# A change to a kernel

A Trainium2 kernel in Tile. Each change is traced through the code before it is run; then its result is given, and at the end why.

## The inputs

From the reference program:

~~~python
kernel_name = 'mk_seq_preln_d2_jaxref_r8_d6b3ec'
~~~

The reference program's inputs, by name, type and shape:

~~~text
L0_attn_x: float32 [2, 1024, 128]
L0_attn_Wq: float32 [16, 64, 128]
L0_attn_bq: float32 [16, 64]
L0_attn_Wk: float32 [16, 64, 128]
L0_attn_bk: float32 [16, 64]
L0_attn_Wv: float32 [16, 64, 128]
L0_attn_bv: float32 [16, 64]
L0_attn_proj: float32 [1024, 128]
L0_ffn_W: float32 [128, 128]
L0_ffn_Wp: float32 [32, 128]
L0_ffn_bp: float32 [32]
L0_ffn_sim: float32 [32, 4]
L0_ffn_temp: float32 [1]
L0_ffn_Wd0: float32 [1, 128]
L0_ffn_Wu0: float32 [128, 1]
L0_ffn_Wd1: float32 [2, 128]
L0_ffn_Wu1: float32 [128, 2]
L0_ffn_Wd2: float32 [4, 128]
L0_ffn_Wu2: float32 [128, 4]
L0_ffn_Wd3: float32 [8, 128]
L0_ffn_Wu3: float32 [128, 8]
L1_attn_W_k: float32 [128, 128]
L1_attn_W_v: float32 [128, 128]
L1_attn_W_o: float32 [128, 128]
L1_ffn_Wr1: float32 [128, 32]
L1_ffn_br1: float32 [32]
L1_ffn_Wr2: float32 [32, 8]
L1_ffn_br2: float32 [8]
L1_ffn_Ws1: float32 [128, 512]
L1_ffn_bs1: float32 [512]
L1_ffn_Ws2: float32 [512, 128]
L1_ffn_bs2: float32 [128]
L1_ffn_We1: float32 [8, 128, 512]
L1_ffn_be1: float32 [8, 512]
L1_ffn_We2: float32 [8, 512, 128]
L1_ffn_be2: float32 [8, 128]
~~~

## The kernel

This version passes the check below. Parts that the changes do not touch are left out, as marked.

~~~python
import math
from contextlib import ExitStack, contextmanager
import concourse.bass as bass
import concourse.tile as tile
from concourse import mybir
from concourse.masks import make_identity
from concourse._compat import with_exitstack
FP = mybir.dt.float32
AF = mybir.ActivationFunctionType
ALU = mybir.AluOpType
AX = mybir.AxisListType
P = 128
EPS = 1e-5
NEG = -1e30
@with_exitstack
def two_layers(ctx: ExitStack, tc: tile.TileContext, a: dict, out: bass.AP):
    nc = tc.nc
    V, S, G, T = nc.vector, nc.scalar, nc.gpsimd, nc.tensor
    B, SEQ, D = a["L0_attn_x"].shape
    H, DH, _ = a["L0_attn_Wq"].shape
    NC = H * DH // P
    NB = SEQ // P
    NT = B * NB
    TOK = B * SEQ
    NG = TOK // 512
    ranks = [a[f"L0_ffn_Wd{i}"].shape[0] for i in range(4)]
    roff = [sum(ranks[:i]) for i in range(4)]
    NR = sum(ranks)
    NP = a["L0_ffn_Wp"].shape[0]
    H1, DK = 16, 8
    NE, _, I = a["L1_ffn_We1"].shape
    NF = I // P
    NH = a["L1_ffn_Wr1"].shape[1]
    const = ctx.enter_context(tc.tile_pool(name="const", bufs=1))
    xnp = ctx.enter_context(tc.tile_pool(name="xnp", bufs=2))
    work = ctx.enter_context(tc.tile_pool(name="work", bufs=3))
    small = ctx.enter_context(tc.tile_pool(name="small", bufs=4))
    banks = {}
    @contextmanager
    def dealt(waits="pool", **tags):
        assert sum(n * size for n, size in tags.values()) == 8
        with tc.tile_pool(name="ps", bufs=1, space=bass.MemoryType.PSUM, reuse_waits=waits) as pool:
            banks.update(pool=pool, tags=tags)
            yield
    def bank(tag):
        n, size = banks["tags"][tag]
        return banks["pool"].tile([P, size, 512], FP, tag=tag, name=f"{tag}p", bufs=n)
    def big():
        return bank("big")
    def tr():
        return bank("tr").rearrange("p o (j q) -> p (o j) q", q=P)
    def acc():
        return bank("acc").rearrange("p o (j q) -> p (o j) q", q=P)
    def mm(o, lhsT, rhs, start=True, stop=True):
        T.matmul(o, lhsT=lhsT, rhs=rhs, start=start, stop=stop)
    def bcast(ap, axis, shape):
        return ap.unsqueeze(axis).to_broadcast(list(shape))
    x = const.tile([P, NT, D], FP, name="x")
    xin = a["L0_attn_x"].rearrange("b (n p) e -> p (b n) e", p=P)
# ... lines 60 to 62 left out
    ident = const.tile([P, P], FP, name="ident")
    make_identity(nc, ident)
    NS = (2 * SEQ + NE * (P - 1)) // P
    dram = ctx.enter_context(tc.tile_pool(name="dram", bufs=1, space=bass.MemoryType.DRAM))
    rows = [dram.tile([SEQ, D], FP, name=f"rows{b}") for b in range(B)]
    given = [dram.tile([NS * P, D], FP, name=f"given{b}") for b in range(B)]
    def rsqrt_parts(y, v, least, op):
        c = small.tile(list(v.shape), FP, tag="rsq", name="rsq")
        def bound():
            V.tensor_scalar(c, v, least, None, op)
        def guess():
            S.activation(y, c, AF.Ln)
            S.activation(y, y, AF.Exp, scale=-0.5)
        def refine():
            V.tensor_tensor(c, c, y, ALU.mult)
            V.tensor_tensor(c, c, y, ALU.mult)
            V.tensor_scalar(c, c, -0.5, 1.5, ALU.mult, ALU.add)
            V.tensor_tensor(y, y, c, ALU.mult)
        return bound, guess, refine
    def rsqrt(*of):
        for part in rsqrt_parts(*of):
            part()
    def layernorm_T():
        xnT = xnp.tile([P, TOK], FP, tag="xnT", name="xnT")
        for g in range(NG):
            mv = small.tile([P, 4, 2], FP, tag="mv", name="mv")
            for j in range(4):
                st = small.tile([P, V.BN_STATS_DIM], FP, tag="st", name="st")
                V.bn_stats(st, x[:, 4 * g + j, :])
                V.bn_aggr(mv[:, j, :], st)
            rstd = small.tile([P, 4], FP, tag="rstd", name="rstd")
            rsqrt(rstd, mv[:, :, 1], EPS, ALU.add)
            t = tr()
            for j in range(4):
                xn = work.tile([P, D], FP, tag="xn", name="xn")
# ... lines 98 to 101 left out
                T.transpose(t[:, j, :], xn, ident)
            V.tensor_copy(xnT[:, bass.ts(g, 512)], t.rearrange("p j q -> p (j q)"))
        return xnT
    def transposed(dst, src):
        n, m = src.shape
        t = tr()
        T.transpose(t[:m, 0, :n], src, ident[:n, :n])
        V.tensor_copy(dst, t[:m, 0, :n])
    wkT = const.tile([P, D], FP, name="wkT")
    m2 = const.tile([P, D], FP, name="m2")
    iota = const.tile([P, 1, NE], FP, name="iota")
    for e in range(NE):
        G.memset(iota[:, :, e : e + 1], float(NE - e))
    wr1 = const.tile([P, NH], FP, name="wr1")
    br1 = const.tile([NH, 1], FP, name="br1")
    wr2 = const.tile([NH, NE], FP, name="wr2")
    br2 = const.tile([P, 1, NE], FP, name="br2")
    be1 = const.tile([P, (NE + 1) * NF], FP, name="be1")
    be2 = const.tile([NE + 1, D], FP, name="be2")
    NQ = H1 // 4
    pre = ExitStack()
    pp0 = pre.enter_context(tc.tile_pool(name="pre", bufs=1, side="right"))
    left = [pp0.tile([P, NB, H1, 32], FP, name="left0")]
    right = [pp0.tile([P, 4, H1, 32], FP, name="right0")]
    lT, rT = [[pp0.tile([P, SEQ], FP, name="lT00")]], [[pp0.tile([P, SEQ], FP, name="rT00")]]
    flat = lambda side, part: side.rearrange("p n h k -> p (n h) k")[:, :, part]
    def fill(side, eng, one):
        eng.memset(flat(side, slice(DK, 32)), 0.0)
        eng.memset(flat(side, slice(one, one + 1)), 1.0)
    def prepare(b, c, one, copies, scratch):
        n = b * NB + 4 * c
        L, R = left[b][:, 4 * c : 4 * c + 4], right[c]
        w = {}
        def sides():
            qp = one()
            for j in range(4):
                mm(qp[:, j, :], xn2T[:, bass.ts(n + j, P)], wkT)
            q3 = qp.rearrange("p j (h k) -> p (j h) k", k=DK)
            copies[0](flat(L, slice(0, DK)), q3)
            (S.mul if copies[1] is S.copy else V.tensor_scalar_mul)(flat(R, slice(0, DK)), q3, 2.0)
            w["sq"] = scratch()
            G.tensor_tensor(w["sq"], flat(L, slice(0, DK)), flat(L, slice(0, DK)), ALU.mult)
        def squares():
            nsq = small.tile([P, 4 * H1], FP, tag="nsq", name="nsq", bufs=1)
            V.tensor_reduce(nsq, w["sq"], AX.X, ALU.add, negate=True)
            V.tensor_copy(flat(L, slice(DK + 1, DK + 2)), nsq.unsqueeze(2))
            copies[1](flat(R, slice(DK, DK + 1)), nsq.unsqueeze(2))
        def turn(g, k):
            src, dst = ((L, lT[b][g]), (R, rT[b][g]))[k]
            t = one()
            for j in range(4):
                T.transpose(t[:, j, :], src[:, j, 4 * g : 4 * g + 4, :].rearrange("p h k -> p (h k)"), ident)
            copies[k](dst[:, c * 512 : (c + 1) * 512], t.rearrange("p j q -> p (j q)"))
        return sides, squares, lambda g, k: lambda: turn(g, k)
    mid = ctx.enter_context(ExitStack())
    side = mid.enter_context(tc.tile_pool(name="side", bufs=1))
    W = NR + 4 + NP
    wall = side.tile([P, D + W], FP, name="wall")
    brow = side.tile([P, 1, W], FP, name="brow")
    wu = side.tile([P, 2, D], FP, name="wu")
    G.memset(wu, 0.0)
    downs = [side.tile([P, P], FP, name=f"down{i}") for i in range(2)]
    for d in downs:
        G.memset(d, 0.0)
    spare = [acc]
    with ExitStack() as l0:
        wp = l0.enter_context(tc.tile_pool(name="l0w", bufs=1))
        wqkvT = wp.tile([P, 3, H * DH], FP, name="wqkvT")
        RH = SEQ // H
        M2 = H // 2
        assert 2 * DH == P and 2 * RH == P and NC == NB and NB == 8
        proj = wp.tile([P, M2, D], FP, name="proj")
        bz = wp.tile([P, H], FP, name="bz")
        bqk = wp.tile([P, 2 * NC], FP, name="bqk")
        mask = wp.tile([P, SEQ], FP, name="mask")
        G.memset(mask, 0.0)
        for r in range(2):
            half = mask[r * DH : (r + 1) * DH, SEQ - P :]
# ... lines 180 to 183 left out
        qkv = l0.enter_context(tc.tile_pool(name="qkv", bufs=3))
        zp = l0.enter_context(tc.tile_pool(name="zp", bufs=3))
        early = l0.enter_context(ExitStack())
        early.enter_context(dealt(big=(2, 2), tr=(2, 1), acc=(2, 1)))
        stage = early.enter_context(tc.tile_pool(name="stage", bufs=1))
        nat = []
        for i, k in enumerate("qkv"):
            w = stage.tile([P, NC, D], FP, name=f"nat_{k}")
# ... lines 192 to 196 left out
        bnat = stage.tile([2 * NC, P], FP, name="bnat")
        for i, k in enumerate("qk"):
            nc.gpsimd.dma_start(
                bnat[i * NC : (i + 1) * NC, :],
                a[f"L0_attn_b{k}"].rearrange("(c two) d -> c (two d)", two=2),
            )
        vnat = stage.tile([H, 2, DH], FP, name="vnat")
# ... lines 204 to 211 left out
        for k, src in names.items():
            raw[k] = stage.tile(list(src.shape), FP, name=f"raw_{k}")
            nc.gpsimd.dma_start(raw[k], src)
        raw["wd"] = stage.tile([NR, D], FP, name="raw_wd")
        raw["wu"] = stage.tile([P, P], FP, name="raw_wu")
# ... lines 217 to 224 left out
        simI = stage.tile([NP, 4 + NP], FP, name="simI")
        nc.gpsimd.dma_start(simI[:, :4], a["L0_ffn_sim"])
        bp = stage.tile([NP, 1], FP, name="bp")
        nc.gpsimd.dma_start(bp, a["L0_ffn_bp"].unsqueeze(1))
        temp = stage.tile([P, 1], FP, name="temp")
# ... lines 230 to 234 left out
        raw["be1"] = stage.tile([(NE + 1) * NF, P], FP, name="raw_be1")
# ... lines 236 to 240 left out
        xn2T = xnp.tile([P, TOK], FP, tag="xnT", name="xn2T")
        for i in range(3):
            for c0 in range(0, NC, 4):
                t = tr()
                for c in range(4):
                    T.transpose(t[:, c, :], nat[i][:, c0 + c, :], ident)
                V.tensor_copy(wqkvT[:, i, c0 * P : (c0 + 4) * P], t.rearrange("p j q -> p (j q)"))
        transposed(bqk, bnat)
        def small_weights():
            sc, dn, pr = D + NR, D, D + NR + 4
# ... lines 251 to 253 left out
            ):
                transposed(dst, raw[k])
            t = tr()
            T.transpose(t[:, 0, :], raw["wu"], ident)
            for j in range(2):
                V.tensor_copy(wu[j * DH : (j + 1) * DH, j, :], t[j * DH : (j + 1) * DH, 0, :])
            sim = simI[:, :4]
            sq = stage.tile([NP, 4], FP, name="simsq")
            V.tensor_tensor(sq, sim, sim, ALU.mult)
            ones = stage.tile([NP, P], FP, name="ones")
            V.memset(ones, 1.0)
            t = tr()
            mm(t[:, 0, :4], ones, sq)
            colscale = stage.tile([P, 4], FP, name="colscale")
            rsqrt(colscale, t[:, 0, :4], 1e-24, ALU.max)
            V.tensor_scalar(temp, temp, float(math.log(1.0 / 0.01)), None, ALU.min)
            S.activation(temp, temp, AF.Exp)
            V.tensor_scalar(colscale, colscale, temp, None, ALU.mult)
            t = tr()
            mm(t[:, 0, :4], raw["wp"], sim)
            V.tensor_tensor(wall[:, sc : sc + 4], t[:, 0, :4], colscale, ALU.mult)
            V.tensor_copy(simI[:, 4:], ident[:NP, :NP])
            V.tensor_scalar(ones, ones, bp, None, ALU.mult)
            t = tr()
            mm(t[:, 0, : 4 + NP], ones, simI)
            V.memset(brow, 0.0)
            V.tensor_copy(brow[:, 0, NR:], t[:, 0, : 4 + NP])
            V.tensor_tensor(brow[:, 0, NR : NR + 4], brow[:, 0, NR : NR + 4], colscale, ALU.mult)
            wvT = stage.tile([P, D], FP, name="wvT")
            woT = stage.tile([P, D], FP, name="woT")
            transposed(wvT, raw["wv"])
            transposed(woT, raw["wo"])
            bd = stage.tile([P, D], FP, name="bd")
            t = tr()
            mm(t[:, 0, :], wvT, wkT)
            V.tensor_scalar(bd, t[:, 0, :], 1.0 / math.sqrt(DK), None, ALU.mult)
            bd3 = bd.rearrange("p (h k) -> p h k", k=DK)
            G.affine_select(
# ... lines 292 to 297 left out
            )
            t = tr()
            mm(t[:, 0, :], bd, woT)
            V.tensor_copy(m2, t[:, 0, :])
        SC = 1.0 / math.sqrt(DH)
        def project(unit):
            b, c = divmod(unit["n"], NC)
            q = unit["q"] = qkv.tile([P, NB, 2, DH], FP, tag="q", name="q")
            k = unit["k"] = qkv.tile([P, SEQ], FP, tag="k", name="k")
            v = unit["v"] = qkv.tile([P, NB, P], FP, tag="v", name="v", bufs=4)
            cols = bass.ts(c, P)
            def heads(which, xs):
                t = acc().rearrange("p j q -> p (j q)")
                for hh in range(2):
                    hs = slice(hh * DH, (hh + 1) * DH)
                    mm(t[hs, :], wqkvT[:, which, c * P + hh * DH : c * P + (hh + 1) * DH], xs)
                return t
            def do_q(j, xs):
                t = heads(0, xs)
                S.activation(
                    q[:, 4 * j : 4 * j + 4].rearrange("p i r u -> p i u r"),
                    t.rearrange("p (i u r) -> p i u r", r=2, u=DH),
                    AF.Identity, bias=bqk[:, c : c + 1], scale=-SC,
                )
            def do_k(j, xs):
                t = heads(1, xs)
                S.activation(k[:, bass.ts(j, 512)], t, AF.Identity, bias=bqk[:, NC + c : NC + c + 1])
            def do_v(j, xs):
                t = acc()
                for i in range(4):
                    for half in range(2):
                        hs = slice(half * DH, (half + 1) * DH)
                        mm(t[hs, i, :], xs[:, i * P + half * DH : i * P + (half + 1) * DH], wqkvT[:, 2, cols])
                S.copy(v[:, 4 * j : 4 * j + 4, :], t)
            out = []
            for f in (do_q, do_k, do_v):
                for j in range(SEQ // 512):
                    xs = xnT[:, b * SEQ + j * 512 : b * SEQ + (j + 1) * 512]
                    out.append(lambda f=f, j=j, xs=xs: f(j, xs))
            return out
        def scores(it):
            i, unit = it["i"], it["unit"]
            n = (i + 1) * P
            it["sc"] = [bank("sc").rearrange("p c q -> p (c q)")[:, :n] for hh in range(2)]
            for o in range(0, n, 512):
                w = min(512, n - o)
                for hh in range(2):
                    hs = slice(hh * DH, (hh + 1) * DH)
                    mm(
                        it["sc"][hh][:, o : o + w],
                        unit["q"][hs, i].rearrange("p r u -> p (r u)"), unit["k"][hs, o : o + w],
                    )
        def weigh(it):
            n = (it["i"] + 1) * P
            it["sum"] = small.tile([P, 2], FP, tag="sums", name="sums")
            it["p"] = []
            for hh in range(2):
                nmax = small.tile([P, 1], FP, tag="nmax", name="nmax")
                p = pp.tile([P, SEQ], FP, tag=f"p{hh}", name=f"p{hh}")
                V.tensor_tensor_reduce(
                    out=p[:, :n], in0=it["sc"][hh], in1=mask[:, SEQ - n :],
                    scale=1.0, scalar=-NEG, op0=ALU.add, op1=ALU.min, accum_out=nmax,
                )
                S.activation(
                    p[:, :n], p[:, :n], AF.Exp, bias=nmax, scale=-1.0,
                    accum_out=it["sum"][:, hh : hh + 1],
                )
                it["p"].append(p)
        def divide(it):
            n = (it["i"] + 1) * P
            r = small.tile([P, 2], FP, tag="rz", name="rz")
            V.reciprocal(r, it["sum"])
            for hh in range(2):
                p = it["p"][hh]
                G.tensor_scalar(p[:, :n], p[:, :n], r[:, hh : hh + 1], SC, ALU.mult, ALU.mult)
        def flip(it, *heads):
            i, g = it["i"], it["i"] // 2
            group = it["group"]
            for hh in heads:
                if i % 2 == 0:
                    group["pT", hh] = tp.tile(
# ... lines 379 to 381 left out
            for k, hh in enumerate(heads):
                it["t", hh] = t[:, :, 4 * k : 4 * k + i + 1, :]
                for j in range(i + 1):
                    for r in range(2):
                        rs = slice(r * DH, (r + 1) * DH)
                        T.transpose(it["t", hh][:, r, j, :], it["p"][hh][rs, bass.ts(j, P)], ident[rs, rs])
        def keep(it, hh):
            i = it["i"]
            copy = (V.tensor_copy, S.copy)[hh]
            copy(
                it["group"]["pT", hh][:, : i + 1, i % 2].rearrange("p j r u -> p r j u"), it["t", hh]
            )
        def attend(group):
# ... lines 395 to 397 left out
            def head(hh):
                for j in range(2 * g + 2):
                    i0 = max(0, j - 2 * g)
                    for r in range(2):
                        mm(
                            z[r * DH : (r + 1) * DH, hh * P + i0 * DH : (hh + 1) * P],
                            v[:, j, hh * DH : (hh + 1) * DH],
                            group["pT", hh][:, j, i0:, r, :],
                            start=j == 0, stop=j == 2 * g + 1,
                        )
            def leave():
                zT, c = unit["zT"], unit["n"] % NC
                V.tensor_tensor(
                    zT[:, :, :, 16 * g : 16 * g + 16].rearrange("p m h q -> p h q m"),
                    z.rearrange("p (h q m) -> p h q m", h=2, m=M2),
                    bz[:, 2 * c : 2 * c + 2].unsqueeze(2).unsqueeze(3).to_broadcast([P, 2, 16, M2]), ALU.add,
                )
                if g == 3:
                    ends.append(unit)
            if g < 2:
                return [lambda: (head(0), head(1), leave())]
            return [lambda: head(0), lambda: (head(1), leave())]
        def finish(unit):
            o2 = acc()
            n, zT = unit["n"], unit["zT"]
            for m in range(M2):
                for hh in range(2):
                    mm(
                        o2[hh * DH : (hh + 1) * DH, 0, :], zT[:, m, hh, :], proj[:, m, :],
                        start=m == 0, stop=m == M2 - 1,
                    )
            V.tensor_tensor(x[:, n, :], o2[:, 0, :], x[:, n, :], ALU.add)
        def measure(pair, j):
            st = small.tile([P, V.BN_STATS_DIM], FP, tag="st", name="st")
            V.bn_stats(st, x[:, pair["n0"] + j, :])
            V.bn_aggr(pair["mv"][:, j, :], st)
        def normed(pair, both):
            n0 = pair["n0"]
            def first():
                pair["mv"] = small.tile([P, 2, 2], FP, tag="mv2", name="mv2")
                measure(pair, 0)
            def start():
                measure(pair, 1)
                pair["rstd"] = small.tile([P, 2], FP, tag="rstd2", name="rstd2")
                pair["parts"] = rsqrt_parts(pair["rstd"], pair["mv"][:, :, 1], EPS, ALU.add)
                pair["parts"][0]()
            def guess():
                pair["parts"][1]()
            def end():
                pair["parts"][2]()
                xn = pair["xn"] = side.tile([P, 2, D], FP, tag="xn2", name="xn2", bufs=2)
                for j in range(2):
                    G.tensor_scalar(
                        xn[:, j, :], x[:, n0 + j, :], pair["mv"][:, j, 0:1], pair["rstd"][:, j : j + 1],
                        ALU.subtract, ALU.mult,
                    )
            return ([first] if both else []) + [start, guess, end]
        def turned(xs, dst):
            t = spare[0]()
            for j in range(xs.shape[1]):
                for half in range(2):
                    hs = slice(half * DH, (half + 1) * DH)
                    mm(t[hs, j, :], xs[:, j, hs], ident)
            S.copy(dst, t[:, : xs.shape[1], :].rearrange("p j q -> p (j q)"))
        def tokens(lhsT, rhs, n, tag):
            t = spare[0]().rearrange("p j q -> p (j q)").rearrange("p (t q) -> p t q", t=2)
            for j in range(2):
                for half in range(2):
                    hs = slice(half * DH, (half + 1) * DH)
                    mm(t[hs, j, :n], lhsT(j)[:, hs], rhs(j))
            o = side.tile([P, 2, n], FP, tag=tag, name=tag)
            S.copy(o, t[:, :, :n])
            return o
        s2 = [P, 2, 4]
        def feed_forward(n0):
            pair = {"n0": n0}
            pair["mv"] = small.tile([P, 2, 2], FP, tag="mv2", name="mv2")
            x2 = x[:, n0 : n0 + 2, :]
            def turn():
                xT = pair["xT"] = side.tile([P, 2 * P], FP, tag="xT", name="xT")
                turned(pair["xn"], xT)
            def project():
                pair["o"] = tokens(lambda j: pair["xT"][:, bass.ts(j, P)], lambda j: wall, D + W, "o")
            def split():
                o = pair["o"]
                G.tensor_tensor(x2, x2, o[:, :, :D], ALU.add)
                r = pair["r"] = side.tile([P, 2, W], FP, tag="r", name="r")
                G.tensor_tensor(r, o[:, :, D:], brow.to_broadcast([P, 2, W]), ALU.add)
                p2 = pair["p2"] = side.tile([P, 2, NP], FP, tag="p2", name="p2")
                G.tensor_tensor(p2, r[:, :, NR + 4 :], r[:, :, NR + 4 :], ALU.mult)
            def rank():
                red = pair["red"] = small.tile([P, 2], FP, tag="red2", name="red2")
                V.tensor_reduce(red, pair["p2"], AX.X, ALU.add)
                pair["norm"] = small.tile([P, 2], FP, tag="norm2", name="norm2")
                pair["parts"] = rsqrt_parts(pair["norm"], red, 1e-24, ALU.max)
                pair["parts"][0]()
            def guess_norm():
                pair["parts"][1]()
            def scale():
                pair["parts"][2]()
                lg = pair["lg"] = small.tile(s2, FP, tag="lg2", name="lg2")
                V.tensor_tensor(lg, pair["r"][:, :, NR : NR + 4], bcast(pair["norm"], 2, s2), ALU.mult)
            def order():
                lg = pair["lg"]
                top = small.tile([P, 2], FP, tag="top2", name="top2")
                hot = pair["hot"] = small.tile(s2, FP, tag="hot2", name="hot2")
                V.tensor_reduce(top, lg, AX.X, ALU.max)
                V.tensor_tensor(hot, lg, bcast(top, 2, s2), ALU.is_equal)
                V.tensor_tensor(lg, lg, bcast(top, 2, s2), ALU.subtract)
            def soften():
                S.activation(pair["lg"], pair["lg"], AF.Exp)
            def choose():
                red, hot, lg, r = pair["red"], pair["hot"], pair["lg"], pair["r"]
                V.tensor_tensor(hot, hot, iota[:, :, :4].to_broadcast(s2), ALU.mult)
                V.tensor_reduce(red, hot, AX.X, ALU.max)
                V.tensor_tensor(hot, hot, bcast(red, 2, s2), ALU.is_equal)
                V.tensor_tensor(hot, hot, lg, ALU.mult)
                V.tensor_reduce(red, lg, AX.X, ALU.add)
                V.reciprocal(red, red)
                V.tensor_tensor(hot, hot, bcast(red, 2, s2), ALU.mult)
            def weight():
                hot, r = pair["hot"], pair["r"]
                d = pair["d"] = downs[(n0 // 2) % 2]
                for e in range(4):
                    part = slice(roff[e], roff[e] + ranks[e])
                    V.tensor_tensor(
                        d.rearrange("p (t k) -> p t k", t=2)[:, :, part], r[:, :, part],
                        hot[:, :, e : e + 1].to_broadcast([P, 2, ranks[e]]), ALU.mult,
                    )
            def turn_down():
                dT = pair["dT"] = side.tile([P, P], FP, tag="dT", name="dT")
                turned(pair["d"].unsqueeze(1), dT)
            def up():
                pair["u"] = tokens(lambda j: pair["dT"], lambda j: wu[:, j, :], D, "u")
            def add():
                G.tensor_tensor(x2, x2, pair["u"], ALU.add)
            def turn_again():
                turned(pair["xn"], xn2T[:, n0 * P : (n0 + 2) * P])
            start, guess, end = normed(pair, False)
            first2, start2, guess2, end2 = normed(pair, True)
            plan = [
                (4, start), (5, guess), (6, end), (8, turn), (9, project), (9, split), (10, rank),
                (11, guess_norm), (12, scale), (14, order), (15, soften), (16, choose), (16, weight),
                (18, turn_down), (21, up), (21, add), (22, first2), (24, start2), (25, guess2), (30, end2),
                (32, turn_again),
            ]
            firsts = (guess, turn, project, guess_norm, soften, turn_down, up, guess2, turn_again)
            return pair, [(at, f in firsts, f) for at, f in plan]
        def scratch():
            q = qkv.tile([P, NB, 2, DH], FP, tag="q", name="sq").rearrange("p i r u -> p (i r u)")
            return q[:, : 4 * H1 * DK].rearrange("p (n k) -> p n k", k=DK)
        def ahead():
            assert not later
            right.append(
                xnp.tile([P, TOK], FP, tag="xnT", name="right1").rearrange("p (n h k) -> p n h k", n=4, h=H1)
            )
            fill(right[1], G, DK + 1)
            (sides0, squares0, turn0), (sides1, squares1, turn1) = [
                prepare(0, c, acc, (S.copy, S.copy), scratch) for c in range(2)
            ]
            turns.extend([turn0, turn1])
            return [sides0, lambda: (squares0(), sides1()), lambda: (squares1(), turn0(0, 0)())] + [
                turn0(0, 1), turn1(0, 0), turn1(0, 1)
            ]
        units = [{"n": n} for n in range(B * NC)]
        for unit in units:
            groups = [{"g": g, "unit": unit} for g in range(NB // 2)]
            unit["items"] = [{"unit": unit, "group": groups[i // 2], "i": i} for i in range(NB)]
        items = []
# ... lines 567 to 572 left out
        transposed(bz, vnat.rearrange("h r d -> h (r d)"))
        V.tensor_scalar(bz, bz, SC, None, ALU.mult)
        V.tensor_scalar(bqk[:, :NC], bqk[:, :NC], -SC, None, ALU.mult)
        small_weights()
        early.close()
        pp = l0.enter_context(tc.tile_pool(name="pp", bufs=3))
        tp = l0.enter_context(tc.tile_pool(name="tp", bufs=1))
        l0.enter_context(dealt(sc=(2, 2), flip=(1, 2), z=(1, 1), acc=(1, 1)))
        for piece in project(units[0]):
            piece()
        zs = bank("z")[:, 0, :]
        longs, shorts, later, ends = [], [], [], []
        LAG = 2
        order = {
            mybir.EngineType.PE, mybir.EngineType.DVE, mybir.EngineType.Activation, mybir.EngineType.Pool
        }
        l0.enter_context(tc.manual_schedule(engines=order))
        fill(left[0], G, DK)
        fill(right[0], G, DK + 1)
        n = 0
        events = {}
        turns = []
        pair = None
        while n < len(items) + LAG or longs or shorts or ends or later:
            it = items[n] if n < len(items) else None
            old = items[n - LAG] if LAG <= n < len(items) + LAG else None
            now = events.pop(n, [])
            if it and it["i"] == 0:
                u = it["unit"]["n"]
                it["unit"]["zT"] = zp.tile([P, M2, 2, RH], FP, tag="zT", name="zT")
                later += project(units[u + 1]) if u + 1 < len(units) else ahead()
            both = old and old["i"] < 4
            if old:
# ... lines 606 to 627 left out
            if ends and (not it or it["i"] == 2 or it["unit"] is units[-1]):
                unit = ends.pop(0)
                finish(unit)
                if unit["n"] % 2 == 0:
                    pair, plan = feed_forward(unit["n"])
                    events.setdefault(n + 6, []).append((False, lambda pair=pair: measure(pair, 0)))
                else:
                    for at, first, f in plan:
# ... lines 636 to 640 left out
            n += 1
    sides = [f for at in sorted(events) for first, f in sorted(events[at], key=lambda e: not e[0])]
    def first_max(hot, top, l, red, shape):
        V.tensor_reduce(top, l, AX.X, ALU.max)
        V.tensor_tensor(hot, l, bcast(top, 2, shape), ALU.is_equal)
        V.tensor_tensor(hot, hot, iota[:, :, : shape[2]].to_broadcast(shape), ALU.mult)
        V.tensor_reduce(red, hot, AX.X, ALU.max)
        V.tensor_tensor(hot, hot, bcast(red, 2, shape), ALU.is_equal)
# ... lines 649 to 651 left out
    def route(b, one, rp, cst):
# ... lines 653 to 655 left out
        new = lambda k, shape, dt=FP: r.setdefault(k, rp.tile(shape, dt, name=f"{k}_{b}"))
        tokens = lambda c: slice((n0 + 4 * c) * P, (n0 + 4 * c + 4) * P)
        def stats(c):
            mv = r["mv"] if c else new("mv", [P, NB, 2])
            for j in range(4 * c, 4 * c + 4):
                st = small.tile([P, V.BN_STATS_DIM], FP, tag="st", name="st")
                V.bn_stats(st, x[:, n0 + j, :])
                V.bn_aggr(mv[:, j, :], st)
        def bound():
            new("rstd", [P, NB])
            r["parts"] = rsqrt_parts(r["rstd"], r["mv"][:, :, 1], EPS, ALU.add)
            r["parts"][0]()
        def guess():
            r["parts"][1]()
        def refine():
            r["parts"][2]()
            new("xn", [P, NB, D])
        def normal(c):
            for j in range(4 * c, 4 * c + 4):
                G.tensor_scalar(
                    r["xn"][:, j, :], x[:, n0 + j, :], r["mv"][:, j, 0:1], r["rstd"][:, j : j + 1],
                    ALU.subtract, ALU.mult,
                )
            nc.sync.dma_start(
                rows[b][4 * c * P : 4 * (c + 1) * P, :].rearrange("(j p) e -> p j e", p=P),
                r["xn"][:, 4 * c : 4 * c + 4, :],
            )
        def turn(c):
            if not xnT1:
                xnT1.append(xnp.tile([P, TOK], FP, tag="xnT", name="xnT1"))
            t = one()
            for j in range(4):
                T.transpose(t[:, j, :], r["xn"][:, 4 * c + j, :], ident)
            V.tensor_copy(xnT1[0][:, tokens(c)], t.rearrange("p j q -> p (j q)"))
        def hidden(c):
            t = one().rearrange("p j q -> p (j q)")
            mm(t[:NH, :], wr1, xnT1[0][:, tokens(c)])
            hT = r["hT"] = rp.tile([NH, 512], FP, tag="rh", name="rh", bufs=1)
            V.tensor_scalar(hT, t[:NH, :], br1, 0.0, ALU.add, ALU.max)
        def logits(c):
            t = one()
            lg = r["lg"] if c else new("lg", s8)
            for j in range(4):
                mm(t[:, j, :NE], r["hT"][:, bass.ts(j, P)], wr2)
            V.tensor_tensor(
                lg[:, 4 * c : 4 * c + 4, :], t[:, :, :NE], br2.to_broadcast([P, 4, NE]), ALU.add
            )
        def gates():
            lg, red = r["lg"], new("red", [P, NB])
            V.tensor_reduce(red, lg, AX.X, ALU.max)
            V.tensor_tensor(lg, lg, bcast(red, 2, s8), ALU.subtract)
        def soften():
            S.activation(r["lg"], r["lg"], AF.Exp)
        def divide():
            lg, red = r["lg"], r["red"]
            V.tensor_reduce(red, lg, AX.X, ALU.add)
            V.reciprocal(red, red)
            V.tensor_tensor(lg, lg, bcast(red, 2, s8), ALU.mult)
        def best():
            lg = r["lg"]
            first_max(new("hot0", s8), new("top0", [P, NB]), lg, r["red"], s8)
            V.scalar_tensor_tensor(
                lg.rearrange("p n e -> p (n e)"), r["hot0"].rearrange("p n e -> p (n e)"), -4.0,
                lg.rearrange("p n e -> p (n e)"), ALU.mult, ALU.add,
            )
        def second():
            first_max(new("hot1", s8), new("top1", [P, NB]), r["lg"], r["red"], s8)
            m = new("m", [P, NB + 1, NE])
            V.memset(m[:, NB:, :], 0.0)
            V.tensor_tensor(m[:, :NB, :], r["hot0"], r["hot1"], ALU.add)
        def rank():
            m = r["m"].rearrange("p n e -> p (n e)")
            t = one().rearrange("p j q -> p (j q)")[:, : (NB + 1) * NE]
            mm(t, cst["before"], m, stop=False)
            for s in range(1, NB + 1):
                mm(t[:, s * NE :], cst["ones"], m[:, : (NB + 1 - s) * NE], start=False, stop=s == NB)
            V.tensor_copy(new("rk", [P, NB + 1, NE]).rearrange("p n e -> p (n e)"), t)
        def place():
# ... lines 734 to 742 left out
            V.tensor_reduce(first, cmp, AX.X, ALU.add)
            V.tensor_scalar(nt, first, float(P), None, ALU.mult)
            V.tensor_tensor(rk[:, :NB, :], rk[:, :NB, :], bcast(nt, 1, s8), ALU.add)
        def slots():
            at = new("at", [P, 2, NB])
            for k in range(2):
                V.tensor_tensor(r["cmp"], r[f"hot{k}"], r["rk"][:, :NB, :], ALU.mult)
                V.tensor_reduce(at[:, k, :], r["cmp"], AX.X, ALU.add)
            V.tensor_copy(new("idx", [P, 2, NB], mybir.dt.int32), at)
        NC2 = 2 * NB
        def tiles():
            at = r["at"].rearrange("p k n -> p (k n)")
            ge = new("ge", [P, NC2, NS + 1])
            V.tensor_tensor(
                ge, bcast(at, 2, [P, NC2, NS + 1]), cst["edge"].to_broadcast([P, NC2, NS + 1]), ALU.is_ge
            )
            place = new("place", [P, NC2])
            V.tensor_reduce(place, ge, AX.X, ALU.add)
            V.tensor_scalar(place, place, -float(P), None, ALU.mult)
            V.tensor_tensor(place, place, at, ALU.add)
        def numbers():
            ge = r["ge"]
            V.tensor_tensor(ge[:, :, :NS], ge[:, :, :NS], ge[:, :, 1:], ALU.subtract)
            less = new("less", [P, NC2])
            V.tensor_tensor(less, cst["token"].rearrange("p k n -> p (k n)"), r["place"], ALU.subtract)
            V.tensor_tensor(ge[:, :, :NS], ge[:, :, :NS], bcast(less, 2, [P, NC2, NS]), ALU.mult)
            new("hot", [P, NC2, P])
        def mark(i0):
            for i in range(i0, i0 + 4):
                V.tensor_scalar(
                    r["hot"][:, i, :], cst["lane"], r["place"][:, i : i + 1], None, ALU.is_equal
                )
        def table():
            t = one().rearrange("p j q -> p (j q)")[:, :NS]
            for i in range(NC2):
                mm(t, r["hot"][:, i, :], r["ge"][:, i, :NS], start=i == 0, stop=i == NC2 - 1)
            V.tensor_scalar(
                new("from", [P, NS], mybir.dt.int32), t, cst["token"][:, 0, 0:1], float(P), ALU.add, ALU.add
            )
        def fetch(q):
            xs = r.setdefault("xs", {})[q] = shared["rp"].tile([P, 4, D], FP, tag="xs", name="xs", bufs=3)
            for j in range(min(4, NS - 4 * q)):
                G.indirect_dma_start(
                    out=xs[:, j, :], out_offset=None, in_=rows[b][:, :],
                    in_offset=bass.IndirectOffsetOnAxis(ap=r["from"][:, 4 * q + j : 4 * q + j + 1], axis=0),
                )
        r["fetch"] = fetch
        def owners():
            g = new("own", [1, NS, NE - 1])
            V.tensor_tensor(
                g, bcast(cst["edge"][:1, 0, :NS], 2, [1, NS, NE - 1]),
                bcast(r["nt"][:1, 1:], 1, [1, NS, NE - 1]), ALU.is_ge,
            )
            e = new("owner", [1, NS])
            V.tensor_reduce(e, g, AX.X, ALU.add)
            V.tensor_scalar(new("row", [1, NS], mybir.dt.int32), e, float(EW), None, ALU.mult)
        def differ():
            V.tensor_tensor(r["top1"], r["top1"], r["top0"], ALU.subtract)
        def soften_two():
            S.activation(r["top1"], r["top1"], AF.Exp, scale=0.5)
        def weights():
            a0, a1 = r["top0"], r["top1"]
            V.tensor_scalar(a0, a1, 1.0, None, ALU.add)
            V.reciprocal(a0, a0)
            V.tensor_tensor(a1, a1, a0, ALU.mult)
            w9 = new("w9", [P, NB, NE + 1])
            V.memset(w9[:, :, NE : NE + 1], 1.0)
            for k in range(2):
                V.tensor_tensor(r[f"hot{k}"], r[f"hot{k}"], bcast(r[f"top{k}"], 2, s8), ALU.mult)
            V.tensor_tensor(w9[:, :, :NE], r["hot0"], r["hot1"], ALU.add)
        def turn_weights(c):
            t = one()
            for j in range(4):
                T.transpose(t[: NE + 1, j, :], r["w9"][:, 4 * c + j, :], ident)
            V.tensor_copy(new(f"wt{c}", [NE + 1, 4, P]), t[: NE + 1])
        cut = lambda g, *of: [lambda c=c: g(c) for c in of]
        f = cut(stats, 0, 1) + [bound, guess, refine] + cut(normal, 0, 1)
        for c in range(2):
            f += [lambda c=c, g=g: g(c) for g in (turn, hidden, logits)]
        f += [gates, soften, divide, best, second, rank, place, slots, tiles, numbers]
        f += cut(mark, 0, 4, 8, 12) + [table, owners]
        f += [differ, soften_two, weights] + cut(turn_weights, 0, 1)
        return r, f
    spare[0] = tr
    def aside():
        sides.pop(0)()
    late = ctx.enter_context(tc.tile_pool(name="late", bufs=1))
    EW = I + NF * D + NF
    wx = late.tile([P, NE, EW], FP, name="wx")
    ws1 = late.tile([P, I], FP, name="ws1")
    ws2 = late.tile([P, NF, D], FP, name="ws2")
    cst = {
        k: late.tile(shape, FP, name=k) for k, shape in (
# ... lines 836 to 839 left out
    def constants():
# ... lines 841 to 849 left out
        )
        count = lambda t, pattern, base, step: G.iota(
            t, pattern=pattern, base=base, channel_multiplier=step, allow_small_or_imprecise_dtypes=True
        )
# ... lines 854 to 857 left out
    with ExitStack() as l1:
        lp = l1.enter_context(tc.tile_pool(name="l1", bufs=1))
        ep = l1.enter_context(tc.tile_pool(name="ep", bufs=3))
        left.append(lp.tile([P, NB, H1, 32], FP, name="left1"))
        fill(left[1], G, DK)
        first = ExitStack()
        fq = first.enter_context(tc.tile_pool(name="first", bufs=1, side="right"))
        for k, sT in (("l", lT), ("r", rT)):
            sT[0] += [fq.tile([P, SEQ], FP, name=f"{k}T0{g}") for g in range(1, NQ)]
            sT.append([lp.tile([P, SEQ], FP, name=f"{k}T1{g}") for g in range(NQ)])
# ... lines 868 to 874 left out
        nc.sync.dma_start(ws2, a["L1_ffn_Ws2"].rearrange("(f p) c -> p f c", p=P))
        l1.enter_context(dealt("tile", big=(3, 2), tr=(1, 1), acc=(1, 1)))
        def weigh(it):
            b, g, half, tt = it["at"]
            e = ep.tile([P, 4, 512], FP, tag="e", name="e", bufs=2)
            sc = [big(), big()]
            for h in range(4):
                r = slice(h * 32, (h + 1) * 32)
                mm(sc[h // 2][:, h % 2, :], lT[b][g][r, bass.ts(tt, P)], rT[b][g][r, bass.ts(half, 512)])
            for pr in range(2):
                S.activation(e[:, 2 * pr : 2 * pr + 2, :], sc[pr], AF.Exp, scale=1.0 / math.sqrt(DK))
            it["e"] = e
        state = {}
        def gather(it):
# ... lines 889 to 897 left out
            if tt == NB - 1:
                cs = ep.tile([P, 4, P], FP, tag="cs", name="cs", bufs=2)
                V.tensor_copy(cs, state["c"])
                return cs
            return None
        ctxs = {}
        def settle(it, cs):
            b, g, half, _ = it["at"]
            t = tr()
            for j in range(4):
                T.transpose(t[:, j, :], cs[:, j, :], ident)
            t4 = t.rearrange("p j (h k) -> p (j h) k", k=32)
            r = small.tile([P, 16, 1], FP, tag="rc", name="rc")
            V.reciprocal(r, t4[:, :, DK : DK + 1])
            if g == 0:
                ctxs[b, half] = ep.tile([P, 4, NQ, 4 * DK], FP, tag="ctx", name="ctx", bufs=2)
            cx = ctxs[b, half]
            V.tensor_tensor(
                cx[:, :, g, :].rearrange("p j (h k) -> p j h k", k=DK),
                t.rearrange("p j (h k) -> p j h k", k=32)[:, :, :, :DK],
                r.rearrange("p (j h) o -> p j h o", h=4).to_broadcast([P, 4, 4, DK]),
                ALU.mult,
            )
            if g == NQ - 1:
                t = tr()
                for j in range(4):
                    T.transpose(t[:, j, :], cx[:, j].rearrange("p g k -> p (g k)"), ident)
                cT = ep.tile([P, 4, P], FP, tag="cT", name="cT", bufs=1)
                V.tensor_copy(cT, t)
                o4 = acc()
                for j in range(4):
                    mm(o4[:, j, :], cT[:, j, :], m2)
                n = b * NB + 4 * half
                V.tensor_tensor(x[:, n : n + 4, :], o4, x[:, n : n + 4, :], ALU.add)
        soon = [turns[c](g, k) for g in range(1, NQ) for c in range(2) for k in range(2)]
        rest = [constants]
        for c in range(2):
            sides1, squares1, turns1 = prepare(
                1, c, tr, (V.tensor_copy, V.tensor_copy),
                lambda: ep.tile([P, 4 * H1, DK], FP, tag="cs", name="sq", bufs=2),
            )
            rest += [sides1, squares1] + [
                lambda t=(turns1(g, 0), turns1(g, 1)): (t[0](), t[1]()) for g in range(NQ)
            ]
        items = [
            {"at": (b, g, half, tt)}
            for b in range(B)
            for g in range(NQ)
            for half in range(SEQ // 512)
            for tt in range(NB)
        ]
        routed = {}
        def biases():
            V.tensor_copy(
                wx[:, :, I + NF * D :], be1[:, : NE * NF].rearrange("p (e f) -> p e f", e=NE)
            )
        done = None
        pieces = []
        for n in range(len(items) + 2):
            if n == len(items) // 2 + 1:
                first.close()
                pre.close()
                r0 = ctx.enter_context(tc.tile_pool(name="r0", bufs=1, side="right"))
                routed[0], pieces = route(0, tr, r0, cst)
                pieces += [biases, lambda: routed[0]["fetch"](0), lambda: routed[0]["fetch"](1)]
            if n < len(items):
                weigh(items[n])
            if done is not None:
                settle(*done)
                done = None
            elif sides or soon:
                for _ in range(min(2, len(sides))):
                    aside()
                if soon:
                    soon.pop(0)()
            elif n % 3 == 2 and rest:
                rest.pop(0)()
            elif n > len(items) // 2 + 2 and pieces:
                pieces.pop(0)()
            if 1 <= n <= len(items):
                cs = gather(items[n - 1])
                if cs is not None:
                    done = (items[n - 1], cs)
    with ExitStack() as f1:
        f1.enter_context(dealt(up=(4, 1), tr=(2, 1), acc=(2, 1)))
        fp = f1.enter_context(tc.tile_pool(name="f1", bufs=1))
        oview = out.rearrange("b (n p) e -> p (b n) e", p=P)
        hidden = f1.enter_context(tc.tile_pool(name="hidden", bufs=2))
        xnT = xnT1[0]
        wxf = wx.rearrange("p e w -> p (e w)")
        routed[1], pieces = route(1, tr, fp, cst)
        sparse = lambda b: [{"b": b, "t": t} for t in range(NS)]
        jobs = sparse(0) + sparse(1) + [{"g": g} for g in range(NG)]
        returned = {}
        def stage(job):
            if "g" not in job:
                row = nc.values_load(
                    routed[job["b"]]["row"][0:1, job["t"] : job["t"] + 1], engines=[mybir.EngineType.DVE],
                    min_val=0, max_val=(NE - 1) * EW, skip_runtime_bounds_check_because="it is a count of comparisons with NE - 1 experts",
                )
                w = job["w"] = fp.tile([P, EW], FP, tag="w", name="w", bufs=4)
                V.tensor_copy(w, wxf[:, bass.ds(row, EW)])
        def turn(job):
            if "g" not in job and job["t"] % 4 == 0:
                xs = routed[job["b"]]["xs"][job["t"] // 4]
                n = min(4, NS - job["t"])
                t = tr()
                for j in range(n):
                    T.transpose(t[:, j, :], xs[:, j, :], ident)
                xsT = returned["xsT"] = fp.tile([P, 4, P], FP, tag="xsT", name="xsT", bufs=2)
                V.tensor_copy(xsT[:, :n, :], t[:, :n, :])
            if "g" not in job:
                job["x"] = returned["xsT"][:, job["t"] % 4, :]
        def up(job):
            if "g" in job:
                h = job["h"] = hidden.tile([P, NF, 512], FP, tag="h", name="h")
                for f in range(NF):
                    t = bank("up").rearrange("p o q -> p (o q)")
                    mm(t, ws1[:, bass.ts(f, P)], xnT[:, bass.ts(job["g"], 512)])
                    S.activation(h[:, f, :], t, AF.Silu, bias=be1[:, NE * NF + f : NE * NF + f + 1])
            else:
                w = job["w"]
                h = job["h"] = hidden.tile([P, NF, P], FP, tag="hs", name="hs", bufs=3)
                t = bank("up").rearrange("p o (f q) -> p (o f) q", f=NF)
                for f in range(NF):
                    mm(t[:, f, :], w[:, bass.ts(f, P)], job["x"])
                for f in range(NF):
                    S.activation(
                        h[:, f, :], t[:, f, :], AF.Silu, bias=w[:, I + NF * D + f : I + NF * D + f + 1]
                    )
        def down(job):
            h = job["h"]
            if "g" in job:
# ... lines 1031 to 1035 left out
                for j in range(4):
                    for f in range(NF):
                        mm(o4[:, j, :], h[:, f, bass.ts(j, P)], ws2[:, f, :], start=f == 0, stop=False)
                    mm(o4[:, j, :], wt[:, j, :], be2, start=False)
                o = fp.tile([P, 4, D], FP, tag="out", name="out", bufs=2)
                V.tensor_tensor(o, o4, x[:, n : n + 4, :], ALU.add)
                nc.sync.dma_start(oview[:, n : n + 4, :], o)
                return
            b, t = job["b"], job["t"]
            w = job["w"]
# ... lines 1046 to 1050 left out
            if t % 4 == 3 or t == NS - 1:
                q, n = t - t % 4, t % 4 + 1
                y = fp.tile([P, 4, D], FP, tag="y", name="y", bufs=3)
# ... lines 1054 to 1057 left out
        def fetch(b, j):
            y = returned[b, j] = fp.tile([P, 2, D], FP, tag="back", name="back", bufs=4)
            for k in range(2):
                G.indirect_dma_start(
                    out=y[:, k, :], out_offset=None, in_=given[b][:, :],
                    in_offset=bass.IndirectOffsetOnAxis(ap=routed[b]["idx"][:, k, j : j + 1], axis=0),
                )
        def combine(b, j):
            for k in range(2):
                V.scalar_tensor_tensor(
                    x[:, b * NB + j, :], returned[b, j][:, k, :], routed[b][f"top{k}"][:, j : j + 1],
                    x[:, b * NB + j, :], ALU.mult, ALU.add,
                )
        f1.enter_context(tc.manual_schedule(engines=order))
        after = {}
        at = lambda n, f, *of: after.setdefault(n, []).append(lambda: f(*of))
        NQS = -(-NS // 4)
        for i in range(2, 2 * NQS):
            b, q = divmod(i, NQS)
            n = 4 * (i - 3) if i < NQS else NS - 2 * (NQS + 3 - i) if i < NQS + 3 else NS + 4 * (i - NQS - 3)
            at(max(n, 0), lambda b, q: routed[b]["fetch"](q), b, q)
        for j in range(NB):
            at(NS + 2 + 2 * j, fetch, 0, j)
# ... lines 1081 to 1089 left out
        stage(jobs[0])
        turn(jobs[0])
        stage(jobs[1])
        for n in range(len(jobs) + 1):
            if n + 1 < len(jobs):
                turn(jobs[n + 1])
            if n < len(jobs):
                up(jobs[n])
            if n + 2 < len(jobs):
                stage(jobs[n + 2])
# ... lines 1100 to 1105 left out
_INS = [
# ... lines 1107 to 1113 left out
def kernel(**inputs):
# ... lines 1115 to 1121 left out
    for name in _INS:
        v = _np.ascontiguousarray(inputs[name])
        arrays[f"in_{name}_dram"] = v
        args[name] = nc.dram_tensor(
# ... lines 1126 to 1128 left out
    out = nc.dram_tensor("out_0_dram", shape, _mybir.dt.from_np(_np.dtype("float32")), kind="ExternalOutput").ap()
    with _tile.TileContext(nc) as tc:
        two_layers(tc, args, out)
    r = _run(nc, [arrays], core_ids=[0])
    return r.results[0]["out_0_dram"]
~~~

## The check

Each version is built for the chip and then run in the instruction-level simulator with its race detector on. The run must end, and the outputs must be finite and agree with the reference within bounds. A version can fail by a data race, a semaphore race, a deadlock, NaN or inf, wrong values, a read of memory that it has not written, or a refusal by the build. The simulator fills memory that was never written with NaN and refuses most reads of bytes that still belong to an earlier tile. Tile gives a tile its slot at its first write; tiles of one tag take their slots in the order in which the code first writes them, while other ready work may be reordered; a deadlock over slots is found when the kernel is built.

## Change 1, to the kernel above

~~~diff
--- before.py
+++ after.py
@@ -146,13 +146,13 @@
             V.tensor_reduce(nsq, w["sq"], AX.X, ALU.add, negate=True)
             V.tensor_copy(flat(L, slice(DK + 1, DK + 2)), nsq.unsqueeze(2))
             copies[1](flat(R, slice(DK, DK + 1)), nsq.unsqueeze(2))
-        def turn(g, k):
+        def turn(g, k, one=one):
             src, dst = ((L, lT[b][g]), (R, rT[b][g]))[k]
             t = one()
             for j in range(4):
                 T.transpose(t[:, j, :], src[:, j, 4 * g : 4 * g + 4, :].rearrange("p h k -> p (h k)"), ident)
             copies[k](dst[:, c * 512 : (c + 1) * 512], t.rearrange("p j q -> p (j q)"))
-        return sides, squares, lambda g, k: lambda: turn(g, k)
+        return sides, squares, lambda *of: lambda: turn(*of)
     mid = ctx.enter_context(ExitStack())
     side = mid.enter_context(tc.tile_pool(name="side", bufs=1))
     W = NR + 4 + NP
@@ -321,7 +321,7 @@
                 )
             def do_k(j, xs):
                 t = heads(1, xs)
-                S.activation(k[:, bass.ts(j, 512)], t, AF.Identity, bias=bqk[:, NC + c : NC + c + 1])
+                V.tensor_scalar(k[:, bass.ts(j, 512)], t, bqk[:, NC + c : NC + c + 1], None, ALU.add)
             def do_v(j, xs):
                 t = acc()
                 for i in range(4):
@@ -536,10 +536,10 @@
             start, guess, end = normed(pair, False)
             first2, start2, guess2, end2 = normed(pair, True)
             plan = [
-                (4, start), (5, guess), (6, end), (8, turn), (9, project), (9, split), (10, rank),
-                (11, guess_norm), (12, scale), (14, order), (15, soften), (16, choose), (16, weight),
-                (18, turn_down), (21, up), (21, add), (22, first2), (24, start2), (25, guess2), (30, end2),
-                (32, turn_again),
+                (4, start), (5, guess), (6, end), (14, turn), (17, project), (17, split), (18, rank),
+                (19, guess_norm), (20, scale), (22, order), (23, soften), (24, choose), (24, weight),
+                (25, turn_down), (29, up), (29, add), (30, first2), (32, start2), (33, guess2), (34, end2),
+                (37, turn_again),
             ]
             firsts = (guess, turn, project, guess_norm, soften, turn_down, up, guess2, turn_again)
             return pair, [(at, f in firsts, f) for at, f in plan]
@@ -929,7 +929,7 @@
                     mm(o4[:, j, :], cT[:, j, :], m2)
                 n = b * NB + 4 * half
                 V.tensor_tensor(x[:, n : n + 4, :], o4, x[:, n : n + 4, :], ALU.add)
-        soon = [turns[c](g, k) for g in range(1, NQ) for c in range(2) for k in range(2)]
+        soon = [turns[c](g, k, tr) for g in range(1, NQ) for c in range(2) for k in range(2)]
         rest = [constants]
         for c in range(2):
             sides1, squares1, turns1 = prepare(
~~~

### Trace

1. The hunks in the diff's order.
 - `prepare.turn` gains a third parameter `one=one`, and the returned factory forwards `*of`. This touches one PSUM tile per turn, `left`/`right`, `lT`/`rT`.
 - `do_k` evacuates its `acc` bank with a DVE `tensor_scalar` add of `bqk`, where it used an ACT Identity. It touches tag `k` (3 slots) and the `acc` bank.
 - `plan` moves nearly every feed-forward piece later. The last is now at 37, formerly 32. It touches `side` tags xn2 (2), xT, o, r, p2, dT, u (1 each), `small` tags (4 slots), `downs`, `x`, `xn2T`.
 - `soon` passes `tr`, so those turns use tag `tr` in place of `acc` in layer 1.

2. Factory calls. `turn0(0, 0)()`, `turn0(0, 1)` and `turns1(g, 0)` give two arguments, so `one` falls to the default, which is bound when `def turn` executes inside `prepare`. That is `acc` for batch 0 and `tr` for batch 1, as before. `turns[c](g, k, tr)` gives three. No call is short or long.

3. Shape under `tr`. `tr()` gives `[P, (o j), q]` from one bank: `[128, 4, 128]` fp32, 2 KiB, exactly what `acc()` gives. `t[:, j, :]` takes a 128x128 transpose, and `copies[k]` is `S.copy` from PSUM to SBUF. Both are legal.

4. Can the move to `tr` starve or cycle? Layer 1 deals big=(3,2), tr=(1,1), acc=(1,1): 6+1+1 = 8 banks. `tr` has one slot. Its users are `settle`, whose first `t` is read by the reciprocal and multiply before the second `tr()`; the sides through `spare[0] = tr`; `prepare(1, ...)`; `soon`; and `route(0, tr, ...)`. Each takes the bank, writes it and reads it before the next call in the code, so no holder waits on a later one. `gather` is partly left out, so where `state["c"]` sits is unseen. Its only printed read is the copy to `cs`. If it holds `acc`, the change removes a rival.

5. `soon` deadline. Items go b, g, half, tt, so g = 1 begins at item 16. `soon` has 3*2*2 = 12 pieces. Settles fall at n = 9, 17, 25 and so on. n = 0 to 8 pops nine, n = 10, 11, 12 the other three. `lT[0][1..3]` are written by n = 12, before `weigh` at 16. `left[0]` is read there, long before `pre.close()` at n = 65.

6. `do_k` operands. `t` is `[128, 512]` fp32 in one PSUM bank, the output is SBUF fp32, and the scalar is `bqk[:, NC+c : NC+c+1]`, `[P, 1]` fp32. The Trainium skill's VectorE page lets a `[P, 1]` operand be read per partition, and its PSUM page allows VectorE reads. There is one tensor input from PSUM, so the two-PSUM-input trap is not met. The value is t + bias, what Identity with scale 1 gave. Only `bqk[:, :NC]` is scaled by -SC, before any `project`, so the k half is untouched.

7. Does `do_k` now cross another engine on its bank? `acc` is a tracked tile with one slot; the next `acc` write waits for the DVE read. In the manual-order stretch DVE may also wait for an old `k` slot. With 3 slots, unit u+1's tile replaces unit u-2's, whose `scores` were issued earlier. Every such wait points back in program order, so no cycle forms. Neighbouring DVE work is ordered by tile accesses.

8. Plan order inside one pair. start 4, guess 5, end 6, turn 14, project 17, split 17, rank 18, guess_norm 19, scale 20, order 22, soften 23, choose 24, weight 24, turn_down 25, up 29, add 29, first2 30, start2 32, guess2 33, end2 34, turn_again 37. Where two share a step, neither moves wrongly: choose and weight are both non-first and the sort is stable; `project` and `up` are first and `split` and `add` are not. Producer precedes consumer throughout.

9. Do pairs collide? A pair starts each 16 items, yet a plan lasts 37, so up to three overlap. With base T:
 - xn2: end at T+6, read by turn at T+14; the previous pair's end2 at T+18, read T+21; the next pair's end at T+22; own end2 at T+34, read T+37; the pair after at T+38. Each takes a slot whose reader is issued already, and at most two are live.
 - xT 14 to 17, o 17, r 17 to 24, p2 17 to 18, dT 25 to 29, u 29: each closes before its repetition 16 later.
 - `downs` 24 to 25, alternating.
 - mv2: first2 at T+30 falls with the measure of the pair two on, also T+30. Live then are that one (to 38) and this one (to 34): two of four.
 - rsq: 4 to 6, 18 to 20, 32 to 34; red2 18 to 24; hot2 22 to 24. Within four.
 `pair["mv"]` is rebound by `first2` at 30, after `end` at 6 used the old one.

10. Is xn2T ready for `ahead`? `ahead` runs when unit 15 begins, n about 120, and its pieces read tiles 0 to 7. Pair 3 ends with unit 7, finished near n = 66 when `it["i"] == 2`; its turn_again is near 103. Were the left-out item order to push the finish to 79, it would be 116. Both lie before 120. The item order is partly unseen, but the slack is wide.

11. More events spill into `sides`. The loop ends near n = 132. Pair 7 (base about 131) leaves 21, pair 6 (base about 114) leaves those past 18, which is 14, and pair 5 (base about 98) leaves turn_again: about 36. The old plan left roughly 28. Two per step need 18 steps: n = 0 to 8, 10 to 16, 18, 19. So sides end near n = 19.

12. Does that delay `rest` past its deadline? `rest` has 1 + 2*6 = 13 pieces at n%3 == 2 without a settle: 20, 23, 26, 29, 32, 35, 38, (41 settles), 44, 47, 50, 53, 56, 59. The thirteenth is at 59. Item 64 is the first to read `lT[1][0]`; the g = 0 piece of c = 1 is tenth, at 50. Even a few more sides leave room. `rest` also waits for empty `sides`, so batch 1's `xn2T` is complete before `sides1` reads it.

13. Layer 1's writes to `x` against late sides. `settle` for b = 0 writes x tiles 0 to 7, while the spilled pairs touch tiles 10 to 15. Disjoint, and tracked anyway. `xnT1` follows `xn2T`'s last reader, since `pieces` start after n = 66.

14. Weighing. No fault was found. The riskiest new accesses are item 64's read of `lT[1][0]` after the longer `sides`, closed by the count in step 12, and `ahead`'s read of `xn2T`, closed by 103 < 120. What remains is the unseen item order and `gather`. The forecast is a pass.

Verdict before the run: it passes the check (chance of passing: 88 in 100).

### Result

The version passed the check. It also gave the right result on a Trainium2 chip.

## Why change 1 passed

A near version read memory that it had not written, or went out of bounds:

~~~text
RuntimeError: Attempt to read data for sbuf tensor xn2T_344 (id: 92) accessed memory that's uninitialized
~~~

From that version to this one:

~~~diff
--- before.py
+++ after.py
@@ -537,8 +537,8 @@
             first2, start2, guess2, end2 = normed(pair, True)
             plan = [
-                (4, start), (5, guess), (6, end), (13, turn), (14, project), (14, split), (16, rank),
-                (17, guess_norm), (20, scale), (22, order), (23, soften), (24, choose), (24, weight),
-                (25, turn_down), (33, up), (33, add), (34, first2), (38, start2), (39, guess2), (44, end2),
-                (53, turn_again),
+                (4, start), (5, guess), (6, end), (14, turn), (17, project), (17, split), (18, rank),
+                (19, guess_norm), (20, scale), (22, order), (23, soften), (24, choose), (24, weight),
+                (25, turn_down), (29, up), (29, add), (30, first2), (32, start2), (33, guess2), (34, end2),
+                (37, turn_again),
             ]
             firsts = (guess, turn, project, guess_norm, soften, turn_down, up, guess2, turn_again)
~~~

The place most likely to break is `turn_again`, which alone writes `xn2T`. `ahead()` queues `sides0` and `sides1`, whose `mm(qp[:, j, :], xn2T[:, bass.ts(n + j, P)], wkT)` reads tiles 0 to 3 and 4 to 7. The rule comes from the code: under `manual_schedule` the read is issued where the code puts it, and an unwritten column has no earlier writer to wait for, so `turn_again` of the pair for tiles 6 and 7 must come first in the code.

If items run unit by unit, `ahead()` is called at n = 120, when unit 15 begins. Unit 7's items end at 63, so its finish falls at an `it["i"] == 2` step, 66 or 74. With `(37, turn_again)` the write falls at 103 or 111, before 120. The near version's `(53, turn_again)` gives 119 or 127. It read unwritten `xn2T`, as the message says, which fits 127 and a finish at 74. Likely the reader was `sides1`; the message names no reader, and the item order and the loop that pops `later` are left out. Pieces spilled into `sides` are safe in both versions, since `elif sides or soon` empties them before any `rest` piece reads batch 1's columns.

The trace in hindsight. The forecast was right. Step 10 decided it: it asked whether pair 3's `turn_again` precedes `ahead`. Its "finished near n = 66" is doubtful: 66 + 53 = 119 is below 120, yet the near version failed. A finish at 74 gives 127 there and 111 here, so "the slack is wide" rested on unseen item order; the margin is then 9 steps. Its fallback of 79, giving 116, still holds. The 12 `soon` pieces are recounted and sound. Step 11's 36 spilled pieces ending at n = 19, and with them step 12's tenth `rest` piece at n = 50, rest on the same early finish (bases 98 and 114). If finishes fall one unit later, pairs 5 and 6 start near 106 and 120, about 46 pieces spill, `sides` ends near n = 24 and the tenth `rest` piece falls at n = 56, still before item 64. The pass settles the doubts over `gather`, the `tr` bank and the DVE `do_k`.

To carry over. When pieces of a hand-ordered plan are moved later, add each new offset to the last producer's start and compare it with the step where the first reader of that tile is issued, taking the latest start the printed conditions allow.
